# A change to a kernel

A Trainium2 kernel in raw Bass. Each change is traced through the code before it is run; then its result is given, and at the end why.

## The inputs

From the reference program:

~~~python
kernel_name = 'mk_xattn_seq_d4_seqx_r4_0c6d8c'
~~~

The reference program's inputs, by name, type and shape:

~~~text
x: float32 [2, 1024, 256]
ctx_1024: float32 [2, 77, 256]
mask_1xS2_bf0: bool [1, 77]
L0_xattn_norm1_scale: float32 [256]
L0_xattn_norm2_scale: float32 [256]
L0_xattn_Wq: float32 [256, 256]
L0_xattn_bq: float32 [256]
L0_xattn_Wk: float32 [256, 256]
L0_xattn_bk: float32 [256]
L0_xattn_Wv: float32 [256, 256]
L0_xattn_bv: float32 [256]
L0_xattn_Wz: float32 [256, 256]
L0_xattn_bz: float32 [256]
L0_xattn_Wgz: float32 [256, 256]
L0_xattn_bgz: float32 [256]
L0_xattn_Wgh: float32 [256, 256]
L0_xattn_bgh: float32 [256]
L0_xattn_Wg1: float32 [256, 64]
L0_xattn_bg1: float32 [64]
L0_xattn_Wg2: float32 [64, 256]
L0_xattn_bg2: float32 [256]
L0_xattn_Wgc1: float32 [256, 64]
L0_xattn_bgc1: float32 [64]
L0_xattn_Wgc2: float32 [64, 256]
L0_xattn_bgc2: float32 [256]
L0_xattn_Awq: float32 [256, 256]
L0_xattn_abq: float32 [256]
L0_xattn_Awk: float32 [256, 256]
L0_xattn_abk: float32 [256]
L0_xattn_Awv: float32 [256, 256]
L0_xattn_abv: float32 [256]
L0_xattn_Awo: float32 [256, 256]
L0_xattn_abo: float32 [256]
L0_xattn_Wf1: float32 [256, 1024]
L0_xattn_bf1: float32 [1024]
L0_xattn_Wf2: float32 [1024, 256]
L0_xattn_bf2: float32 [256]
L1_xattn_norm1_w: float32 [256]
L1_xattn_norm1_b: float32 [256]
L1_xattn_norm2_w: float32 [256]
L1_xattn_norm2_b: float32 [256]
L1_xattn_norm3_w: float32 [256]
L1_xattn_norm3_b: float32 [256]
L1_xattn_gamma1: float32 [256]
L1_xattn_gamma2: float32 [256]
L1_xattn_fc1_w: float32 [4, 256]
L1_xattn_fc1_b: float32 [4]
L1_xattn_fc2_w: float32 [256, 4]
L1_xattn_fc2_b: float32 [256]
L2_xattn_Wq: float32 [256, 256]
L2_xattn_bq: float32 [256]
L2_xattn_Wk: float32 [256, 256]
L2_xattn_bk: float32 [256]
L2_xattn_Wv: float32 [256, 256]
L2_xattn_bv: float32 [256]
L2_xattn_Wo: float32 [256, 256]
L2_xattn_ln_gamma: float32 [256]
L2_xattn_ln_beta: float32 [256]
L3_xattn_m_norm_w: float32 [256]
L3_xattn_in_proj_w: float32 [256, 1288]
L3_xattn_conv_w: float32 [768, 4]
L3_xattn_conv_b: float32 [768]
L3_xattn_dt_bias: float32 [8]
L3_xattn_A_log: float32 [8]
L3_xattn_D_skip: float32 [8]
L3_xattn_gnorm_w: float32 [512]
L3_xattn_out_proj_w: float32 [512, 256]
L3_xattn_ca_ln_w: float32 [256]
L3_xattn_ca_ln_b: float32 [256]
L3_xattn_Wq: float32 [256, 256]
L3_xattn_Wk: float32 [256, 256]
L3_xattn_Wv: float32 [256, 256]
L3_xattn_Wo: float32 [256, 256]
~~~

## The kernel

This version passes the check below. Parts that the changes do not touch are left out, as marked.

~~~python
from contextlib import ExitStack
import numpy as np
import concourse.bass as bass
from concourse import mybir
F32 = mybir.dt.float32
BF16 = mybir.dt.bfloat16
I32 = mybir.dt.int32
U8 = mybir.dt.uint8
ALU = mybir.AluOpType
ACT = mybir.ActivationFunctionType
AX = mybir.AxisListType
P = 128
B, S, D, M = 2, 1024, 256, 77
DC = D // P
T = 512
J = S // T
SUB = T // P
SLOTS = 8
ROWC = -(-SLOTS * M // P)
HALF = 4 * M
FF = 1024
DQ = D // 4
DI, DS, HM, PD = 512, 128, 8, 64
XBC = (DI + 2 * DS) // P
TAPS = 4
HEADS0, HEADS2, HEADS3 = 8, 16, 8
SWEEPS_BF, SWEEPS_F = 2, 3
FALLBACK_TEST = ALU.is_lt
TOL = 2.0 ** -20
def layout():
    vec, at = {}, 0
# ... lines 32 to 54 left out
CONST = {"ident": (0, 128), "mean": (128, 256), "last": (256, 384), "m32": (384, 388), "m16": (388, 396),
         "future": (396, 524), "ones": (524, 652), "eps6": (652, 653), "eps5": (653, 654), "den": (654, 660), "neg": (660, 661)}
NCONST = 661
# ... lines 58 to 60 left out
    def put(name, v):
        c[:, CONST[name][0]:CONST[name][1]] = v
# ... lines 63 to 82 left out
def xattn_stack_kernel(nc, xT, ctxT, mask, vecs, m0, m1, m2, rows6, consts, rowconsts, outT):
    vcol, nvec, mats, sizes = layout()
    with ExitStack() as ctx:
        def sb(name, shape, dt=F32):
            return ctx.enter_context(nc.sbuf_tensor(name, shape, dt))
        sems = {}
        SHARED = (
# ... lines 90 to 105 left out
        before, home = {}, {}
# ... lines 107 to 111 left out
        STARTED = {"vector": ("opg", "x1", "x3", "x4", "y", "xh"), "gpsimd": ("dx",)}
# ... lines 113 to 115 left out
        def begin(eng, engine):
            for name in STARTED[engine]:
                eng.sem_inc(sem(name), 1)
        def sem(name):
            name = home.get(name, name)
            if name not in sems:
                sems[name] = ctx.enter_context(nc.semaphore(name))
            return sems[name]
        def after(name, n):
            return sem(name), n + before.get(name, 0)
        X = sb("X", [P, DC, B, S])
        CX = sb("CX", [P, DC, B * M])
        CN = sb("CN", [P, NCONST])
        RC = sb("RC", [8, HM * P + T])
        VC = sb("VC", [P, nvec])
        WA = sb("WA", [P, sizes[0]])
        WB = sb("WB", [P, sizes[2]])
        R6 = WA[0:6, sizes[1]:sizes[1] + 5 * D].rearrange("p (a n) -> p a n", a=5)
        KB = sb("KB", [P, B, 2, 2 * HALF])
        VB = sb("VB", [P, B, 2, 6, P])
        VS = sb("VS", [M, B, D])
        CB = sb("CB", [P, 32])
        MX = sb("MX", [P, B, 2, SLOTS])
        IR = sb("IR", [P, B * J, SUB])
        RS = sb("RS", [P, B, 2, SLOTS])
        ARENA = 26640
        AR = sb("AR", [P, ARENA])
        ps = ctx.enter_context(nc.psum_tensor("ps", [P, 8, 512], F32))
        def cn(name, rows=P):
            return CN[0:rows, CONST[name][0]:CONST[name][1]]
        def v(name, k=0):
            return VC[:, vcol[name][0] + k:vcol[name][0] + k + 1]
        def w(name, chunks):
            which, lo, hi = mats[name]
            return (WA, WA, WB)[which][:, lo:hi].rearrange("p (c n) -> p c n", c=chunks)
        class Carver:
            def __init__(self, at=0):
                self.at = at
            def take(self, *shape, parts=P):
                n = int(np.prod(shape))
                a = AR[0:parts, self.at:self.at + n]
                self.at += n
                assert self.at <= ARENA, self.at
                if len(shape) == 1:
                    return a
                names = "abcdef"[:len(shape)]
                pat = "p (" + " ".join(names) + ") -> p " + " ".join(names)
                return a.rearrange(pat, **{k: s for k, s in zip(names[:-1], shape[:-1])})
        c1 = Carver()
        XN = c1.take(DC, B, S)
        H = c1.take(DC, B, J, T + 1)
        lower = c1.at
        Z = c1.take(DC, B, S)
        ZG = c1.take(DC, B, S)
        OPG = c1.take(DC, B, S)
        sweeps_at = c1.at
        UG = [[c1.take(T) for _ in range(DC)] for _ in range(B)]
        GZ = [[c1.take(T) for _ in range(DC)] for _ in range(B)]
        AA = [[c1.take(T) for _ in range(DC)] for _ in range(B)]
        HB = VB[:, :, :, :, :].rearrange("p a b c d -> p (a b c d)")[:, 0:DC * B * J * (T + 2) // 2].bitcast(BF16).rearrange(
            "p (c b j s) -> p c b j s", c=DC, b=B, j=J)
        WGB = KB[:, :, :, :].rearrange("p a b c -> p (a b c)")[:, 0:DC * D // 2].bitcast(BF16).rearrange(
            "p (c n) -> p c n", c=DC)
        OKC = sb("OKC", [P, 8])
        TOT = sb("TOT", [1, 4])
        FLAG = sb("FLAG", [1, 4], I32)
        UX = sb("UX", [P, 4, DC, B])
        c1b = Carver(sweeps_at)
        SQ = [c1b.take(DC, T) for _ in range(B)]
        RT = [c1b.take(T) for _ in range(B)]
        GG = [c1b.take(T) for _ in range(B)]
        UNITS = range(B * J)
# ... lines 188 to 190 left out
        GB = [c1c.take(DC, T) for _ in range(B)]
        assert c1c.at <= lower
        c3 = Carver(lower)
        QS = [c3.take(DC, T) for _ in range(B)]
        PT = [c3.take(6, T) for _ in range(B)]
        ST = [c3.take(DC, T) for _ in range(B)]
        PF = [[c3.take(ROWC * P) for _ in range(2)] for _ in range(B)]
        PR = [[PF[b][k][:, 0:SLOTS * M].rearrange("p (h m) -> p h m", h=SLOTS) for k in range(2)] for b in range(B)]
        XC = [c3.take(DC, T) for _ in range(B)]
        RTB = [c3.take(T) for _ in range(B)]
        FH = [[QS[b][:, k, :] if k < 2 else PT[b][:, k - 2, :] for k in range(8)] for b in range(B)]
        c4 = Carver(c3.at)
        NX = c4.take(DC, B * M)
        NXS = c4.take(DC, B * M)
        NF = c4.take(B, 4)
        FT6 = c4.take(DC, 6)
        ET6 = c4.take(DC, 6)
        UT = c4.take(B, SUB * J, 8)
        MN = c4.take(B, SUB * J, 4)
        MB = c4.take(B * SUB * J * 2).bitcast(BF16).rearrange("p (b t k) -> p b t k", b=B, t=SUB * J)
        MR = c4.take(B, SUB * J)
# ... lines 212 to 217 left out
        GS = c4r.take(8)
        U5 = c4r.take(B, S)
        UP = c4r.take(3 * B * S // 2).bitcast(BF16).rearrange("p (k b s) -> p k b s", k=3, b=B)
        ROWS1 = 9 * 6
        flat = VB[:, :, :, :, :].rearrange("p a b c d -> p (a b c d)")
        YP = flat[:, 0:3 * B * S // 2].bitcast(BF16).rearrange("p (k b s) -> p k b s", k=3, b=B)
        flat = KB[:, :, :, :].rearrange("p a b c -> p (a b c)")
        US = flat[:, 0:B * S // 2].bitcast(BF16).rearrange("p (b s) -> p b s", b=B)
        YS = flat[:, B * S // 2:B * S].bitcast(BF16).rearrange("p (b s) -> p b s", b=B)
# ... lines 227 to 234 left out
        UR = WU1
        WU = [ST[b][:, 0, :] for b in range(B)]
        RM = [ST[b][:, 1, :] for b in range(B)]
        c7 = Carver(0)
        XBW = XBC * (T + TAPS - 1)
        xb = [c7.take(XBW) for _ in range(B)]
        XB = [a.rearrange("p (c n) -> p c n", c=XBC) for a in xb]
        CV = [c7.take(XBC, T) for _ in range(B)]
        ZS = [c7.take(SUB, DI) for _ in range(B)]
        LAM = [c7.take(T) for _ in range(B)]
        ROWS = [c7.take(T) for _ in range(B)]
        LNG = [c7.take(T) for _ in range(B)]
        RB = [c7.take(HM, P) for _ in range(B)]
        BT = [c7.take(224) for _ in range(B)]
        STATE = [c7.take(DI) for _ in range(B)]
        HIST = [c7.take(XBC, TAPS - 1) for _ in range(B)]
        XN3 = [c7.take(DC, T) for _ in range(B)]
        YT = [c7.take(DI) for _ in range(B)]
        IDB = c7.take(P // 2).bitcast(BF16)
        FUTB = c7.take(P // 2).bitcast(BF16)
        SSQ = c7.take(B, SUB)
        SSR = c7.take(B, SUB)
        EEN = c7.take(B, HM)
        SQ7 = [CV[b][:, 0:2, :] for b in range(B)]
        RT7 = [CV[b][:, 2, :] for b in range(B)]
        ET = YT
        DM = [xb[b][:, 0:1024].rearrange("p (h n) -> p h n", h=HM) for b in range(B)]
        XTK = [xb[b][:, 1024:1536] for b in range(B)]
        DTX = [xb[b][:, 1536:2048] for b in range(B)]
        WX = [xb[b][:, 2048:2560] for b in range(B)]
        SE = [xb[b][:, 2560:3072] for b in range(B)]
        TOT6 = sb("TOT6", [6, 2])
        MKU = sb("MKU", [P, -(-M // 4)], I32)
        KEEP = sb("KEEP", [P, M])
        NEG3 = sb("NEG3", [3, HALF], BF16)
        ONESB = sb("ONESB", [3, P], BF16)
        class Chain:
            PER = 160
            def __init__(self, eng, name):
                self.eng, self.sem, self.base, self.n, self.j = eng, sem(name), 0, 0, 0
            def link(self, ins):
                self.n += 1
                ins.then_inc(self.sem, 1)
                self.eng.wait_ge(self.sem, self.j * self.PER + (self.base + self.n))
            def enter(self, j):
                self.base += self.n
                self.n, self.j = 0, j
            def turn(self):
                assert self.n < self.PER, self.n
                self.eng.sem_inc(self.sem, self.PER - self.n)
            def leave(self, trips):
                self.base += self.PER * trips
                self.n, self.j = 0, 0
        def mm(out, lhsT, rhs, first=True, last=True):
            return nc.tensor.matmul(out, lhsT, rhs, start=first, stop=last)
        def nk(j, per, k):
            return j * per + (k + 1)
        def n2(j, b):
            return nk(j, B, b)
        def tj(j):
            return bass.ds(j * T, T)
        def feat(w_, c, mo):
            return w_[:, c, mo * P:(mo + 1) * P]
        def bc(a, n, axis):
            a = a.unsqueeze(axis)
            shape = list(a.shape)
            shape[axis] = n
            return a.broadcast_to(shape)
        def bank(b, k):
            return ps[:, 4 * b + k, :]
        def bank1(q, k):
            return ps[:, 2 * q + k, :]
        def part_of(q):
            return q % B, slice(q // B * T, (q // B + 1) * T)
        BS = range(B)
        vidx = {"CQb": 0, "gcb": 2, "zgb": 3, "xob": 5, "q3b": 7, "A": 9}
        def cb(name, k=0):
            return CB[:, vidx[name] + k:vidx[name] + k + 1]
        CQ = w("WqT", 2)
        CG = w("WkT", 2)
        NORMS = {"r1": 0, "r2": B * J, "l1": 2 * B * J, "x3": 3 * B * J, "r3": 4 * B * J, "l3": 5 * B * J}
        CENTRED = {"l1": 0, "x3": B * J, "l3": 2 * B * J}
        DIAGS = {"r1": 0, "r2": B * J, "l1": 2 * B * J, "den": 4 * B * J, "x3": 4 * B * J + 2 * B, "r3": 5 * B * J + 2 * B, "l3": 6 * B * J + 2 * B}
        RT_OF = {"r1": RTR1, "r2": RTB, "l1": RT1, "x3": RTB, "r3": RT7, "l3": RTB}
        LAYER = {"a0": 0, "a2": 1, "a3": 2}
        STEPS = {"a0": 0, "a2": 8 * J, "a3": 24 * J}
        CHUNKS = {"a0": 0, "a2": 4 * J, "a3": 8 * J}
        def spread_pe(to, diag, width=T, rows=P):
            return mm(to[0:rows, 0:width], cn("ones")[:, 0:rows], diag[:, 0:width])
        def diagonal(diag, col):
            nc.vector.tensor_tensor(diag.rearrange("p (k n) -> p k n", k=SUB), bc(cn("ident"), SUB, 1), bc(col, P, 2), ALU.mult).then_inc(sem("diag"), 1)
        def norm_pe(pe, p, j, sq, mean, units=BS, at=bank):
# ... lines 327 to 338 left out
        def norm_act(act, p, j, src, sq, eps, mean, xc=None, units=BS, at=bank):
            for b in units:
                if mean:
                    act.wait_ge(*after("norm_xc", CENTRED[p] + n2(j, b)))
                nc.scalar.activation(sq[b][:, :, :], xc[b] if mean else src(b), ACT.Square).then_inc(sem("norm_sq"), 1)
            for b in units:
                act.wait_ge(*after("norm_ms", NORMS[p] + n2(j, b)))
                nc.scalar.activation(IR[:, b, :], at(b, 1)[:, 0:SUB], ACT.Sqrt, bias=cn(eps)).then_inc(sem("norm_rt"), 1)
        def norm_dve(dve, ch, p, j, src, rt, out, mean, xc=None, sq=None, units=BS, at=bank):
            if mean:
                for b in units:
                    nc.vector.tensor_tensor(sq[b][:, 0, :], src(b)[:, 0], src(b)[:, 1], ALU.add).then_inc(sem("norm_sum"), 1)
                for b in units:
                    dve.wait_ge(*after("norm_mean", CENTRED[p] + n2(j, b)))
                    nc.vector.tensor_tensor(xc[b], src(b), bc(at(b, 0), DC, 1), ALU.subtract).then_inc(sem("norm_xc"), 1)
            for b in units:
                dve.wait_ge(*after("norm_sq", NORMS[p] + n2(j, b)))
                nc.vector.tensor_tensor(sq[b][:, 0], sq[b][:, 0], sq[b][:, 1], ALU.add).then_inc(sem("norm_sqs"), 1)
            for b in units:
                dve.wait_ge(*after("norm_rt", NORMS[p] + n2(j, b)))
                ch.link(nc.vector.reciprocal(IR[:, b, :], IR[:, b, :]))
                diagonal(rt[b], IR[:, b, :])
            for b in units:
                dve.wait_ge(*after("norm_r", NORMS[p] + n2(j, b)))
                nc.vector.tensor_tensor(out(b), xc[b] if mean else src(b), bc(at(b, 1), DC, 1), ALU.mult).then_inc(sem("norm_xn"), 1)
        def prep_pe(pe, p, wk, wv):
            for g in range(2):
                for c in range(DC):
                    last = mm(ps[:, g, 0:B * M], feat(wk, c, g), CX[:, c, :], c == 0, c == DC - 1)
                last.then_inc(sem("kv_kp"), 1)
            for b in BS:
                for c in range(DC):
                    last = mm(ps[0:M, 2, b * D:(b + 1) * D], CX[:, c, b * M:(b + 1) * M], wv[:, c, :], c == 0, c == DC - 1)
            last.then_inc(sem("kv_vp"), 1)
        def prep_act(act, p):
            act.wait_ge(*after("kv_vp", LAYER[p] + 1))
            nc.scalar.activation(VS[:, :, :].rearrange("m b n -> m (b n)"), ps[0:M, 2, :], ACT.Copy).then_inc(sem("kv_vs"), 1)
        def prep_dve(dve, ch, p, bias, hg, masked=False):
            for g in range(2):
                dve.wait_ge(*after("kv_kp", 2 * LAYER[p] + g + 1))
                for b in BS:
                    out = KB[:, b, g, 0:hg * M].rearrange("p (h m) -> p h m", h=hg)
                    ins = nc.vector.scalar_tensor_tensor(out=out, in0=bc(ps[:, g, b * M:(b + 1) * M], hg, 1), scalar=v(bias, g) if bias else 0.0,
                                                         in1=bc(cn("m32" if hg == 4 else "m16"), M, 2), op0=ALU.add, op1=ALU.mult)
                    if masked:
                        ch.link(ins)
                        ins = nc.vector.tensor_tensor(out, out, bc(KEEP[:, :], hg, 1), ALU.mult)
                    ins.then_inc(sem("kv_kb"), 1)
        def prep_sp(sp, p, hg):
            sp.wait_ge(*after("kv_vz", LAYER[p] + 1))
            sp.wait_ge(*after("kv_vs", LAYER[p] + 1))
            width = P // hg
            for head, m, k, chunk, part in pieces(hg):
                g = head // hg
                for b in BS:
                    sp.dma_start(VB[part:part + k, b, g, chunk, head % hg * width:(head % hg + 1) * width],
                                 VS[m:m + k, b, head * width:(head + 1) * width]).then_inc(sem("kv_vb"), 16)
        def pieces(hg):
            out = []
            for head in range(2 * hg):
                m = 0
                while m < M:
                    chunk, part = divmod(M * (head % SLOTS) + m, P)
                    k = min(M - m, P - part)
                    out.append((head, m, k, chunk, part))
                    m += k
            return out
        def steps(units):
            return [(u, s, b) for u in range(units) for s in range(SUB) for b in BS]
        def attn_pe(pe, p, j, units, masked=False):
            seq = steps(units)
            per = len(seq)
            pe.wait_ge(*after("kv_kb", 4 * (LAYER[p] + 1)))
            done = [0, 0]
            for n in range(per + 2):
                if n < per:
                    u, s, b = seq[n]
                    pe.wait_ge(*after("att_q", CHUNKS[p] + nk(j, 4, 2 * b + 1)))
                    if n >= 2:
                        pe.wait_ge(*after("att_ex", STEPS[p] + nk(j, per, n - 2)))
                    for half in range(2):
                        chunk = half if units == 1 else u
                        cols = slice(0, HALF) if units == 1 else slice(half * HALF, (half + 1) * HALF)
                        last = mm(bank(b, half)[:, 0:HALF], QS[b][:, chunk, s * P:(s + 1) * P], KB[:, b, chunk, cols], True, not masked)
                        if masked:
                            last = mm(bank(b, half)[:, 0:HALF], ONESB[0:3, :], NEG3[0:3, :], False, True)
                    last.then_inc(sem("att_sc"), 1)
                if n >= 2:
                    u, s, b = seq[n - 2]
                    pe.wait_ge(*after("att_pn", STEPS[p] + nk(j, per, n - 2)))
                    if n >= 4:
                        pe.wait_ge(*after("att_ta", STEPS[p] + nk(j, per, n - 4)))
                    if done[b]:
                        pe.wait_ge(*after("att_ctx", CHUNKS[p] + nk(j, 4, ctx_at(units, done[b] - 1, b))))
                    flat = PF[b][((n - 2) // 2) % 2]
                    for k in range(ROWC):
                        last = nc.tensor.transpose(bank(b, 2 + k // 4)[:, (k % 4) * P:(k % 4 + 1) * P], flat[:, k * P:(k + 1) * P], cn("ident"))
                    last.then_inc(sem("att_tr"), 1)
                    if s == SUB - 1:
                        pe.wait_ge(*after("att_ta", STEPS[p] + nk(j, per, n - 2)))
                        if not any(done):
                            pe.wait_ge(*after("kv_vb", 16 * sum(B * len(pieces(h)) for h in (4, 8, 4)[:LAYER[p] + 1])))
                        for g in range(2 if units == 1 else 1):
                            chunks = range(HALF * g // P, (HALF * (g + 1) - 1) // P + 1) if units == 1 else range(ROWC)
                            for k in chunks:
                                last = mm(bank(b, 2 + g), VB[:, b, g if units == 1 else u, k, :], PT[b][:, k, :], k == chunks[0], k == chunks[-1])
                            last.then_inc(sem("att_pv"), 1)
                            done[b] += 1
        def ctx_at(units, k, b):
            return 2 * b + k if units == 1 else 2 * k + b
        def attn_act(act, p, j, units, bias):
            seq = steps(units)
            per = len(seq)
            done = [0, 0]
            for n in range(per + 2):
                if n < per:
                    u, s, b = seq[n]
                    k = (n // 2) % 2
                    pr = PR[b][k]
                    act.wait_ge(*after("att_mx", STEPS[p] + nk(j, per, n)))
                    for h in range(4, SLOTS):
                        nc.scalar.activation(pr[:, h, 0:M], bank(b, 1)[:, (h - 4) * M:(h - 3) * M], ACT.Exp, bias=MX[:, b, k, h:h + 1],
                                             accum_out=RS[:, b, k, h:h + 1])
                    act.wait_ge(*after("att_sh", STEPS[p] + nk(j, per, n)))
                    nc.scalar.activation(pr[:, 0:4, 0:M], pr[:, 0:4, 0:M], ACT.Exp).then_inc(sem("att_ex"), 1)
                if n >= 2:
                    u, s, b = seq[n - 2]
                    act.wait_ge(*after("att_tr", STEPS[p] + nk(j, per, n - 2)))
                    tr = ps[:, 4 * b + 2:4 * b + 4, :].rearrange("p g (k t) -> p (g k) t", k=4)
                    nc.scalar.activation(PT[b][:, 0:ROWC, s * P:(s + 1) * P], tr[:, 0:ROWC, :], ACT.Copy).then_inc(sem("att_ta"), 1)
                    if s == SUB - 1:
                        for g in range(2 if units == 1 else 1):
                            at = ctx_at(units, done[b], b)
                            act.wait_ge(*after("att_pv", CHUNKS[p] + nk(j, 4, at)))
                            if bias:
                                nc.scalar.activation(ST[b][:, done[b], :], bank(b, 2 + g), ACT.Identity, bias=v(bias, done[b])).then_inc(sem("att_ctx"), 1)
                            else:
                                nc.scalar.activation(ST[b][:, done[b], :], bank(b, 2 + g), ACT.Copy).then_inc(sem("att_ctx"), 1)
                            done[b] += 1
        def attn_dve(dve, ch, p, j, units):
            seq = steps(units)
            per = len(seq)
            for n in range(per + 1):
                if n < per:
                    u, s, b = seq[n]
                    k = (n // 2) % 2
                    pr = PR[b][k]
                    sc = ps[:, 4 * b:4 * b + 2, 0:HALF].rearrange("p g (h m) -> p g h m", h=4)
                    pr4 = pr.rearrange("p (g h) m -> p g h m", g=2)[:, :, :, 0:M]
                    mx = MX[:, b, k, :].rearrange("p (g h) -> p g h", g=2)
                    dve.wait_ge(*after("att_sc", STEPS[p] + nk(j, per, n)))
                    nc.vector.tensor_reduce(mx, sc, AX.X, ALU.max, negate=True).then_inc(sem("att_mx"), 1)
                    dve.wait_ge(*after("att_mx", STEPS[p] + nk(j, per, n)))
                    nc.vector.tensor_tensor(pr4[:, 0], sc[:, 0], bc(mx[:, 0], M, 2), ALU.add).then_inc(sem("att_sh"), 1)
                if 1 <= n <= per:
                    b = seq[n - 1][2]
                    k = ((n - 1) // 2) % 2
                    dve.wait_ge(*after("att_ex", STEPS[p] + nk(j, per, n - 1)))
                    ch.link(nc.vector.tensor_reduce(RS[:, b, k, 0:4], PR[b][k][:, 0:4, 0:M], AX.X, ALU.add))
                    nc.vector.reciprocal(RS[:, b, k, :], RS[:, b, k, :]).then_inc(sem("att_ri"), 1)
        def attn_pool(pool, p, j, units):
            seq = steps(units)
            per = len(seq)
            for n, (u, s, b) in enumerate(seq):
                k = (n // 2) % 2
                pr = PR[b][k][:, :, 0:M]
                pool.wait_ge(*after("att_ri", STEPS[p] + nk(j, per, n)))
                nc.gpsimd.tensor_tensor(pr, pr, bc(RS[:, b, k, :], M, 2), ALU.mult).then_inc(sem("att_pn"), 1)
        def pool_takes(q, mo):
            return q % 2 == 1 and mo == 1
        def lin_pe(pe, sig, j, wname_or_ap, rhs, order, ready=None):
            for b in BS:
                if ready is not None:
                    ready(b)
                for mo in range(DC):
                    for c in range(DC):
                        last = mm(bank(b, order[mo]), feat(wname_or_ap, c, mo), rhs(b, c), c == 0, c == DC - 1)
                    last.then_inc(sem(sig), 1)
        block = ctx.enter_context(nc.Block())
        def xs(b, j):
            return X[:, :, b, tj(j)]
        @block.sync
        def _(sp):
            sp.dma_start(VC[:, :], vecs).then_inc(sem("ld_vec"), 16)
            sp.dma_start(CN[:, :], consts).then_inc(sem("ld_cn"), 16)
            sp.dma_start(CX[:, :, :].rearrange("p c n -> p (c n)"), ctxT).then_inc(sem("ld_cx"), 16)
            a, z_ = mats["WqT"][1], mats["Awo"][2]
            sp.dma_start(WA[:, a:z_], m0[:, a:z_]).then_inc(sem("ld_w0"), 16)
            sp.dma_start(WA[:, 0:a], m0[:, 0:a]).then_inc(sem("ld_kv0"), 16)
            sp.dma_start(WA[:, z_:sizes[0]], m0[:, z_:sizes[0]]).then_inc(sem("ld_ffn"), 16)
            sp.dma_start(RC[:, :], rowconsts).then_inc(sem("ld_rc"), 16)
            sp.dma_start(WB[:, :], m2).then_inc(sem("ld_w12"), 16)
            sp.dma_start(MKU[:, :], mask.broadcast_to([P, -(-M // 4)])).then_inc(sem("ld_mask"), 16)
            prep_sp(sp, "a0", 4)
            sp.wait_ge(*after("x1", B * J))
            sp.dma_start(WA[0:6, sizes[1]:sizes[1] + 5 * D], rows6).then_inc(sem("ld_r6"), 16)
            sp.dma_start(WA[:, 0:sizes[1]], m1).then_inc(sem("ld_w3"), 16)
            sp.wait_ge(*after("y1s", 1))
            sp.wait_ge(*after("u_low", B * J))
            sp.wait_ge(*after("y_low", B * J))
            for k in range(9):
                sp.dma_start(US[6 * k:6 * k + 6], UP[0:6, k // 3]).then_inc(sem("pairs"), 16)
                sp.dma_start(YS[6 * k:6 * k + 6], YP[0:6, k % 3]).then_inc(sem("pairs"), 16)
            sp.wait_ge(*after("mrow", B))
            sp.dma_start(US[ROWS1:ROWS1 + 3], MP3[0:3]).then_inc(sem("pairs"), 16)
            prep_sp(sp, "a2", 8)
            prep_sp(sp, "a3", 4)
            with sp.Fori(0, J) as j:
                for b in BS:
                    sp.wait_ge(*after("y", n2(j, b)))
                    sp.dma_start(outT[:, :, b, tj(j)], X[:, :, b, tj(j)]).then_inc(sem("st"), 16)
            sp.wait_ge(*after("st", 16 * B * J))
# ... lines 551 to 554 left out
            def products(j, factors):
                for q in range(2 * B):
                    jj, b = q // B, q % B
                    for mo in range(DC):
                        pool.wait_ge(*after("g", nk(j, 8, 2 * q + mo)))
                        if factors and pool_takes(q, mo):
                            pool.wait_ge(*after("h", nk(j, 8, 4 + 2 * q + mo)))
                            nc.gpsimd.tensor_tensor(AA[b][mo], OPG[:, mo, b, jj * T:(jj + 1) * T], UG[b][mo], ALU.subtract)
                        nc.gpsimd.tensor_tensor(GZ[b][mo], UG[b][mo], Z[:, mo, b, jj * T:(jj + 1) * T], ALU.mult).then_inc(sem("gz"), 1)
# ... lines 564 to 635 left out
        def _(pe):
# ... lines 637 to 681 left out
            def sweep(j, hin, wgt, rough=False):
                for q in range(2 * B):
                    jj, b = q // B, q % B
                    pe.wait_ge(*after("h", nk(j, 8, 2 * q + 1)))
                    for mo in range(DC):
                        for c in range(DC):
                            last = mm(bank(b, 2 * jj + mo), wgt[:, c, mo * P:(mo + 1) * P], hin[:, c, b, jj, 0:T], c == 0, c == DC - 1 and not rough)
                        if rough:
                            last = mm(bank(b, 2 * jj + mo), cn("ident"), ZG[:, mo, b, jj * T:(jj + 1) * T], False, True)
                        last.then_inc(sem("hm"), 1)
# ... lines 692 to 714 left out
            pe.wait_ge(*after("ld_ffn", 16))
            pe.wait_ge(*after("kv_kb", 4 * (LAYER["a0"] + 1)))
            pe.wait_ge(*after("kv_vs", LAYER["a0"] + 1))
            with pe.Fori(0, J) as j:
                pe.wait_ge(*after("x1", j * B))
                lin_pe(pe, "q0_mm", j, CQ, lambda b, c: XN[:, c, b, tj(j)], (0, 1))
                attn_pe(pe, "a0", j, 1)
                for b in BS:
                    pe.wait_ge(*after("att_ctx", CHUNKS["a0"] + nk(j, 4, 2 * b + 1)))
                    for mo in range(DC):
                        for c in range(DC):
                            mm(bank(b, mo), feat(w("Awo", 2), c, mo), ST[b][:, c, :], c == 0, False)
# ... lines 727 to 861 left out
            prep_pe(pe, "a2", w("Wk2", 2), w("Wv2", 2))
            pe.wait_ge(*after("kv_kb", 4 * (LAYER["a2"] + 1)))
            pe.wait_ge(*after("kv_vs", LAYER["a2"] + 1))
            with pe.Fori(0, J) as j:
                pe.wait_ge(*after("x3", j * 4))
                lin_pe(pe, "q2_mm", j, w("Wq2", 2), lambda b, c: X[:, c, b, tj(j)], (0, 1))
                attn_pe(pe, "a2", j, 2)
                for b in BS:
                    pe.wait_ge(*after("att_ctx", CHUNKS["a2"] + nk(j, 4, 2 + b)))
                    for mo in range(DC):
                        for c in range(DC):
                            last = mm(bank(b, mo), feat(w("Wo2", 2), c, mo), ST[b][:, c, :], c == 0, c == DC - 1)
# ... lines 874 to 885 left out
            pe.wait_ge(*after("q3w", 1))
            pe.wait_ge(*after("kv_kb", 4 * (LAYER["a3"] + 1)))
            pe.wait_ge(*after("kv_vs", LAYER["a3"] + 1))
            with pe.Fori(0, J) as j:
                pe.wait_ge(*after("x4", j * B))
# ... lines 891 to 940 left out
                        mm(bank(b, 1)[:, 384:392], cn("last"), BT[b][:, P + 32:P + 40]).then_inc(sem("een_mm"), 1)
# ... lines 942 to 977 left out
            with pe.Fori(0, J) as j:
# ... lines 979 to 981 left out
                for b in BS:
                    pe.wait_ge(*after("att_q", CHUNKS["a3"] + nk(j, 4, 2 * b + 1)))
                attn_pe(pe, "a3", j, 1, True)
                for b in BS:
                    pe.wait_ge(*after("att_ctx", CHUNKS["a3"] + nk(j, 4, 2 * b + 1)))
                    for mo in range(DC):
                        for c in range(DC):
                            last = mm(bank(b, mo), feat(w("Wo3", 2), c, mo), ST[b][:, c, :], c == 0, c == DC - 1)
                        last.then_inc(sem("y_mm3"), 1)
        @block.scalar
        def _(act):
# ... lines 993 to 996 left out
            with act.Fori(0, J) as j:
                act.wait_ge(*after("opg", j * B))
                for b in BS:
                    for mo in range(DC):
                        act.wait_ge(*after("z_mm", nk(j, 4, 2 * b + mo)))
                        nc.scalar.activation(Z[:, mo, b, tj(j)], bank(b, 2 + mo), ACT.Identity, bias=v("bz", mo)).then_inc(sem("z"), 1)
                act.wait_ge(*after("wready", 1))
                for b in BS:
                    act.wait_ge(*after("g_mm", n2(j, b)))
                    nc.scalar.activation(GG[b], bank(b, 1), ACT.Gelu_apprx_tanh, bias=cb("gcb")).then_inc(sem("gg"), 1)
                for b in BS:
                    for k, (dst, bias, to) in enumerate(((GB[b][:, 0], v("bg2", 0), 3), (GB[b][:, 1], v("bg2", 1), 1),
# ... lines 1009 to 1011 left out
            def gates(j, rough):
                for q in range(2 * B):
                    jj, b = q // B, q % B
                    for mo in range(DC):
                        if rough:
                            act.wait_ge(*after("hm", nk(j, 8, 2 * q + mo)))
                            act.wait_ge(*after("h", nk(j, 8, 4 + 2 * q + mo)))
                        else:
                            act.wait_ge(*after("u", nk(j - (SWEEPS_BF + 1), 8, 2 * q + mo)))
                        nc.scalar.activation(UG[b][mo], bank(b, 2 * jj + mo) if rough else UG[b][mo], ACT.Sigmoid).then_inc(sem("g"), 1)
# ... lines 1022 to 1045 left out
            with act.Fori(0, J) as j:
                act.wait_ge(*after("x1", j * B))
                for b in BS:
                    for mo in range(DC):
                        act.wait_ge(*after("q0_mm", nk(j, 4, 2 * b + mo)))
                        nc.scalar.activation(QS[b][:, mo, :], bank(b, mo), ACT.Identity, bias=cb("CQb", mo)).then_inc(sem("att_q"), 1)
                attn_act(act, "a0", j, 1, "abv0")
                for b in BS:
                    act.wait_ge(*after("xr", n2(j, b)))
                norm_act(act, "r2", j, lambda b: xs(b, j), ST, "eps6", False)
                for k in range(8):
                    for b in BS:
                        act.wait_ge(*after("f1_mm", nk(j, 16, 2 * k + b)))
                        nc.scalar.activation(FH[b][k], bank(b, k % 2), ACT.Gelu_apprx_tanh, bias=v("bf1", k)).then_inc(sem("ff"), 1)
            act.wait_ge(*after("cn_xc", 1))
            nc.scalar.activation(ST[0][:, :, 0:B * M], XC[0][:, :, 0:B * M], ACT.Square).then_inc(sem("cn_sq"), 1)
            act.wait_ge(*after("cn_ms", 1))
            nc.scalar.activation(RTB[0][:, 0:B * M], bank(0, 1)[:, 0:B * M], ACT.Sqrt, bias=cn("eps5")).then_inc(sem("cn_rt"), 1)
            for t, k in ((FT6, 2), (ET6, 3)):
                act.wait_ge(*after("s_mm", k - 1))
                nc.scalar.activation(t[:, :, :], ps[:, k, 0:16].rearrange("p (c n) -> p c n", c=DC)[:, :, 0:6], ACT.Copy).then_inc(sem("ft6"), 1)
            act.wait_ge(*after("g6_mm", 2))
            nc.scalar.activation(G6[0:6, 0:6], ps[0:6, 4, 0:6], ACT.Copy, scale=1.0 / D).then_inc(sem("g6"), 1)
            nc.scalar.activation(GS[0:6, 0:6], ps[0:6, 5, 0:6], ACT.Copy, scale=D ** -0.5).then_inc(sem("g6"), 1)
            act.wait_ge(*after("nf_mm", 1))
            nc.scalar.activation(NF[0:M, :, :], ps[0:M, 6, 0:16].rearrange("p (b n) -> p b n", b=B)[:, :, 0:4], ACT.Copy).then_inc(sem("nf"), 1)
            norm_act(act, "l1", 0, None, SQ1, "eps5", True, XC1, UNITS, bank1)
            for q in UNITS:
# ... lines 1074 to 1098 left out
            for q in UNITS:
                b, span = part_of(q)
                act.wait_ge(*after("ur", q + 1))
                nc.scalar.activation(UP[0:6, 1, b, span], UR[q][0:6, :], ACT.Copy).then_inc(sem("u_parts"), 1)
                act.wait_ge(*after("yr", q + 1))
                nc.scalar.activation(YP[0:6, 1, b, span], YR[q][0:6, :], ACT.Copy).then_inc(sem("y_parts"), 1)
            for b in BS:
                act.wait_ge(*after("mr_mm", b + 1))
                nc.scalar.activation(MP3[0:3, b, :], ps[0:3, 4 * b:4 * b + 2, :].rearrange("p k n -> p (k n)"), ACT.Copy).then_inc(sem("mrow"), 1)
            for half in range(2):
                for k in range(SUB * J):
# ... lines 1110 to 1114 left out
            with act.Fori(0, J) as j:
                act.wait_ge(*after("x3", j * 4))
                for b in BS:
                    for mo in range(DC):
                        act.wait_ge(*after("q2_mm", nk(j, 4, 2 * b + mo)))
                        nc.scalar.activation(QS[b][:, mo, :], bank(b, mo), ACT.Identity, bias=v("bq2", mo)).then_inc(sem("att_q"), 1)
                attn_act(act, "a2", j, 2, "bv2")
                norm_act(act, "x3", j, None, ST, "eps5", True, XC)
            prep_act(act, "a3")
            nc.scalar.activation(cb("A")[0:8], v("alog")[0:8], ACT.Exp).then_inc(sem("expa"), 1)
            with act.Fori(0, J) as j:
# ... lines 1126 to 1129 left out
                for b in BS:
                    act.wait_ge(*after("hx", n2(j, b)))
                    for k in range(XBC):
                        act.wait_ge(*after("xbc_mm", nk(j, 12, XBC * b + k)))
                        nc.scalar.activation(XB[b][:, k, TAPS - 1:], bank(b, k % 4), ACT.Copy).then_inc(sem("xbc"), 1)
                    for k in range(XBC):
                        act.wait_ge(*after("xbc", nk(j, 12, XBC * b + k)))
                        act.wait_ge(*after("norm_xn", NORMS["r3"] + n2(j, b)))
                        nc.scalar.activation(CV[b][:, k, :], XB[b][:, k, 0:T], ACT.Identity, bias=v("convb", k), scale=v("convw", 4 * k)).then_inc(sem("cv0"), 1)
                for b in BS:
                    act.wait_ge(*after("dt1", n2(j, b)))
# ... lines 1141 to 1158 left out
                for s in range(SUB):
                    for b in BS:
# ... lines 1161 to 1164 left out
                        act.wait_ge(*after("bt_mm", nk(j, 8, k)))
                        nc.scalar.activation(BT[b], bank(b, 1)[:, 0:224], ACT.Copy).then_inc(sem("bt"), 1)
                        act.wait_ge(*after("dmm", nk(j, 8, k)))
                        act.wait_ge(*after("cv", nk(j, 12, 11)))
                        nc.scalar.activation(DM[b], ps[:, 4 * b + 2:4 * b + 4, :].rearrange("p k (h n) -> p (k h) n", h=4), ACT.Exp).then_inc(sem("dme"), 1)
                for b in BS:
# ... lines 1171 to 1173 left out
                    act.wait_ge(*after("ssq", nk(j, 8, 4 * b + 3)))
                    nc.scalar.activation(SSR[:, b, :], SSQ[:, b, :], ACT.Sqrt, scale=1.0 / DI, bias=cn("eps5")).then_inc(sem("ssr"), 1)
                for b in BS:
                    for s in range(SUB):
                        act.wait_ge(*after("ut7_mm", nk(j, 8, 4 * b + s)))
                        nc.scalar.activation(CV[b][:, 0:4, s * P:(s + 1) * P], bank(b, s % 2).rearrange("p (c n) -> p c n", c=4), ACT.Copy).then_inc(sem("ut"), 1)
            with act.Fori(0, J) as j:
                act.wait_ge(*after("x4", B * J))
                act.wait_ge(*after("y", j * B))
                norm_act(act, "l3", j, None, ST, "eps5", True, XC)
                for b in BS:
                    for mo in range(DC):
                        act.wait_ge(*after("q3_mm", nk(j, 4, 2 * b + mo)))
                        nc.scalar.activation(QS[b][:, mo, :], bank(b, 2 + mo), ACT.Identity, bias=cb("q3b", mo)).then_inc(sem("att_q"), 1)
                attn_act(act, "a3", j, 1, None)
        @block.vector
        def _(dve):
            begin(dve, "vector")
# ... lines 1192 to 1198 left out
            TT, TS, STT = nc.vector.tensor_tensor, nc.vector.tensor_scalar, nc.vector.scalar_tensor_tensor
# ... lines 1200 to 1304 left out
            dve.wait_ge(*after("pr0", 4))
            with dve.Fori(0, J) as j:
                ch.enter(j)
                attn_dve(dve, ch, "a0", j, 1)
                for b in BS:
                    for mo in range(DC):
                        xd = X[:, mo, b, tj(j)]
                        dve.wait_ge(*after("xr_mm", nk(j, 4, 2 * b + mo)))
                        ch.link(STT(out=xd, in0=bank(b, mo), scalar=cb("xob", mo), in1=xd, op0=ALU.add, op1=ALU.add))
                        ins = TT(xd, xd, H[:, mo, b, bass.ds(j, 1), 1:T + 1].rearrange("p a n -> p (a n)"), ALU.add)
                    ins.then_inc(sem("xr"), 1)
                for b in BS:
                    dve.wait_ge(*after("xr", n2(j, b)))
                norm_dve(dve, ch, "r2", j, lambda b: xs(b, j), RTB, lambda b: XC[b], False, None, ST)
                for b in BS:
                    dve.wait_ge(*after("f2_mm", n2(j, b)))
                    for mo in range(DC):
                        xd = X[:, mo, b, tj(j)]
                        ins = STT(out=xd, in0=bank(b, 2 + mo), scalar=v("bf2", mo), in1=xd, op0=ALU.add, op1=ALU.add)
                    ins.then_inc(sem("x1"), 1)
                ch.turn()
            ch.leave(J)
# ... lines 1327 to 1420 left out
            prep_dve(dve, ch, "a2", "bk2", 8)
            with dve.Fori(0, J) as j:
                ch.enter(j)
                attn_dve(dve, ch, "a2", j, 2)
                for b in BS:
                    for mo in range(DC):
                        xd = X[:, mo, b, tj(j)]
# ... lines 1428 to 1456 left out
            ET_A = cb("A")[0:8]
# ... lines 1458 to 1465 left out
            with dve.Fori(0, J) as j:
# ... lines 1467 to 1471 left out
                def conv(b, ks):
                    for k in ks:
                        dve.wait_ge(*after("cv0", nk(j, 12, XBC * b + k)))
                        for tap in range(1, TAPS):
                            ins = STT(out=CV[b][:, k, :], in0=XB[b][:, k, tap:tap + T], scalar=v("convw", 4 * k + tap), in1=CV[b][:, k, :],
                                      op0=ALU.mult, op1=ALU.add)
                            if tap < TAPS - 1:
                                ch.link(ins)
                        ins.then_inc(sem("cv"), 1)
# ... lines 1481 to 1530 left out
                for b in BS:
                    dve.wait_ge(*after("ssr", n2(j, b)))
                    ch.link(nc.vector.reciprocal(SSR[:, b, :], SSR[:, b, :]))
                    ins = TT(ZS[b][:, :, :], ZS[b][:, :, :], bc(SSR[:, b, :], DI, 2), ALU.mult)
                    ins.then_inc(sem("yn"), 1)
                for b in BS:
                    for mo in range(DC):
                        xd = X[:, mo, b, tj(j)]
                        dve.wait_ge(*after("x4_mm", nk(j, 4, 2 * b + mo)))
                        ins = TT(xd, bank(b, 2 + mo), xd, ALU.add)
                    ins.then_inc(sem("x4"), 1)
                ch.turn()
            ch.leave(J)
            dve.wait_ge(*after("pr0", 8))
            dve.wait_ge(*after("x4", B * J))
            with dve.Fori(0, J) as j:
                ch.enter(j)
                norm_dve(dve, ch, "l3", j, lambda b: xs(b, j), RTB, lambda b: XC[b], True, XC, ST)
                attn_dve(dve, ch, "a3", j, 1)
                for b in BS:
                    for mo in range(DC):
                        xd = X[:, mo, b, tj(j)]
                        dve.wait_ge(*after("y_mm3", nk(j, 4, 2 * b + mo)))
                        ins = TT(xd, bank(b, mo), xd, ALU.add)
                    ins.then_inc(sem("y"), 1)
                ch.turn()
            ch.leave(J)
def pack_cols(a, n):
    out = np.zeros((n * P,), np.float32)
    a = np.asarray(a).reshape(-1)
    out[:a.size] = a
    return out.reshape(n, P).T
def kernel(**inputs):
# ... lines 1564 to 1568 left out
    f = np.float32
    def chunks(a):
        k, n = a.shape
        return a.reshape(k // P, P, n).transpose(1, 0, 2).reshape(P, -1)
    vecs = np.zeros((P, nvec), f)
    def put(name, a, n):
        vecs[:, vcol[name][0]:vcol[name][1]] = pack_cols(a, n)
# ... lines 1576 to 1593 left out
    def putm(name, a):
        which, lo, hi = mats[name]
        packs[which][:, lo:hi] = a
# ... lines 1597 to 1620 left out
    args = [nc.dram_tensor(f"in_{k}", a.shape, mybir.dt.from_np(a.dtype), kind="ExternalInput").ap() for k, a in arrays.items()]
    out = nc.dram_tensor("out", (P, DC, B, S), F32, kind="ExternalOutput").ap()
# ... lines 1623 to 1627 left out
~~~

## The check

Each version is built for the chip and then run in the instruction-level simulator with its race detector on. The run must end, and the outputs must be finite and agree with the reference within bounds. A version can fail by a data race, a semaphore race, a deadlock, NaN or inf, wrong values, a read of memory that it has not written, or a refusal by the build. The simulator fills memory that was never written with NaN and refuses most reads of bytes that still belong to an earlier tile.

## Change 1, to the kernel above

~~~diff
--- before.py
+++ after.py
@@ -409,8 +409,7 @@
             seq = steps(units)
             per = len(seq)
             pe.wait_ge(*after("kv_kb", 4 * (LAYER[p] + 1)))
-            done = [0, 0]
-            for n in range(per + 2):
+            for n in range(per + 3):
                 if n < per:
                     u, s, b = seq[n]
                     pe.wait_ge(*after("att_q", CHUNKS[p] + nk(j, 4, 2 * b + 1)))
@@ -423,33 +422,29 @@
                         if masked:
                             last = mm(bank(b, half)[:, 0:HALF], ONESB[0:3, :], NEG3[0:3, :], False, True)
                     last.then_inc(sem("att_sc"), 1)
-                if n >= 2:
+                if 2 <= n < per + 2:
                     u, s, b = seq[n - 2]
                     pe.wait_ge(*after("att_pn", STEPS[p] + nk(j, per, n - 2)))
                     if n >= 4:
-                        pe.wait_ge(*after("att_ta", STEPS[p] + nk(j, per, n - 4)))
-                    if done[b]:
-                        pe.wait_ge(*after("att_ctx", CHUNKS[p] + nk(j, 4, ctx_at(units, done[b] - 1, b))))
+                        pe.wait_ge(*after("att_ctx", STEPS[p] + nk(j, per, n - 4)))
                     flat = PF[b][((n - 2) // 2) % 2]
                     for k in range(ROWC):
                         last = nc.tensor.transpose(bank(b, 2 + k // 4)[:, (k % 4) * P:(k % 4 + 1) * P], flat[:, k * P:(k + 1) * P], cn("ident"))
                     last.then_inc(sem("att_tr"), 1)
-                    if s == SUB - 1:
-                        pe.wait_ge(*after("att_ta", STEPS[p] + nk(j, per, n - 2)))
-                        if not any(done):
-                            pe.wait_ge(*after("kv_vb", 16 * sum(B * len(pieces(h)) for h in (4, 8, 4)[:LAYER[p] + 1])))
-                        for g in range(2 if units == 1 else 1):
-                            chunks = range(HALF * g // P, (HALF * (g + 1) - 1) // P + 1) if units == 1 else range(ROWC)
-                            for k in chunks:
-                                last = mm(bank(b, 2 + g), VB[:, b, g if units == 1 else u, k, :], PT[b][:, k, :], k == chunks[0], k == chunks[-1])
-                            last.then_inc(sem("att_pv"), 1)
-                            done[b] += 1
-        def ctx_at(units, k, b):
-            return 2 * b + k if units == 1 else 2 * k + b
-        def attn_act(act, p, j, units, bias):
+                if n >= 3:
+                    u, s, b = seq[n - 3]
+                    if n == 3:
+                        pe.wait_ge(*after("kv_vb", 16 * sum(B * len(pieces(h)) for h in (4, 8, 4)[:LAYER[p] + 1])))
+                    pe.wait_ge(*after("att_ta", STEPS[p] + nk(j, per, n - 3)))
+                    for g in range(2 if units == 1 else 1):
+                        chunks = range(HALF * g // P, (HALF * (g + 1) - 1) // P + 1) if units == 1 else range(ROWC)
+                        for k in chunks:
+                            last = mm(bank(b, 3)[:, (1 + g) * P:(2 + g) * P], VB[:, b, g if units == 1 else u, k, :], PT[b][:, k, s * P:(s + 1) * P],
+                                      k == chunks[0], k == chunks[-1])
+                    last.then_inc(sem("att_pv"), 1)
+        def attn_act(act, p, j, units):
             seq = steps(units)
             per = len(seq)
-            done = [0, 0]
             for n in range(per + 2):
                 if n < per:
                     u, s, b = seq[n]
@@ -466,19 +461,19 @@
                     act.wait_ge(*after("att_tr", STEPS[p] + nk(j, per, n - 2)))
                     tr = ps[:, 4 * b + 2:4 * b + 4, :].rearrange("p g (k t) -> p (g k) t", k=4)
                     nc.scalar.activation(PT[b][:, 0:ROWC, s * P:(s + 1) * P], tr[:, 0:ROWC, :], ACT.Copy).then_inc(sem("att_ta"), 1)
-                    if s == SUB - 1:
-                        for g in range(2 if units == 1 else 1):
-                            at = ctx_at(units, done[b], b)
-                            act.wait_ge(*after("att_pv", CHUNKS[p] + nk(j, 4, at)))
-                            if bias:
-                                nc.scalar.activation(ST[b][:, done[b], :], bank(b, 2 + g), ACT.Identity, bias=v(bias, done[b])).then_inc(sem("att_ctx"), 1)
-                            else:
-                                nc.scalar.activation(ST[b][:, done[b], :], bank(b, 2 + g), ACT.Copy).then_inc(sem("att_ctx"), 1)
-                            done[b] += 1
-        def attn_dve(dve, ch, p, j, units):
+        def attn_dve(dve, ch, p, j, units, bias):
             seq = steps(units)
             per = len(seq)
-            for n in range(per + 1):
+            for n in range(per + 4):
+                if n >= 4:
+                    u, s, b = seq[n - 4]
+                    dve.wait_ge(*after("att_pv", STEPS[p] + nk(j, per, n - 4)))
+                    if bias is None:
+                        ins = nc.vector.tensor_copy(ST[b][:, :, s * P:(s + 1) * P], bank(b, 3)[:, P:3 * P].rearrange("p (g t) -> p g t", g=2))
+                    for g in range(2 if units == 1 else 1) if bias else ():
+                        c = g if units == 1 else u
+                        ins = nc.vector.tensor_scalar(ST[b][:, c, s * P:(s + 1) * P], bank(b, 3)[:, (1 + g) * P:(2 + g) * P], v(bias, c), None, ALU.add)
+                    ins.then_inc(sem("att_ctx"), 1)
                 if n < per:
                     u, s, b = seq[n]
                     k = (n // 2) % 2
@@ -720,7 +715,7 @@
                 lin_pe(pe, "q0_mm", j, CQ, lambda b, c: XN[:, c, b, tj(j)], (0, 1))
                 attn_pe(pe, "a0", j, 1)
                 for b in BS:
-                    pe.wait_ge(*after("att_ctx", CHUNKS["a0"] + nk(j, 4, 2 * b + 1)))
+                    pe.wait_ge(*after("att_ctx", STEPS["a0"] + nk(j, 8, 6 + b)))
                     for mo in range(DC):
                         for c in range(DC):
                             mm(bank(b, mo), feat(w("Awo", 2), c, mo), ST[b][:, c, :], c == 0, False)
@@ -867,7 +862,7 @@
                 lin_pe(pe, "q2_mm", j, w("Wq2", 2), lambda b, c: X[:, c, b, tj(j)], (0, 1))
                 attn_pe(pe, "a2", j, 2)
                 for b in BS:
-                    pe.wait_ge(*after("att_ctx", CHUNKS["a2"] + nk(j, 4, 2 + b)))
+                    pe.wait_ge(*after("att_ctx", STEPS["a2"] + nk(j, 16, 14 + b)))
                     for mo in range(DC):
                         for c in range(DC):
                             last = mm(bank(b, mo), feat(w("Wo2", 2), c, mo), ST[b][:, c, :], c == 0, c == DC - 1)
@@ -983,7 +978,7 @@
                     pe.wait_ge(*after("att_q", CHUNKS["a3"] + nk(j, 4, 2 * b + 1)))
                 attn_pe(pe, "a3", j, 1, True)
                 for b in BS:
-                    pe.wait_ge(*after("att_ctx", CHUNKS["a3"] + nk(j, 4, 2 * b + 1)))
+                    pe.wait_ge(*after("att_ctx", STEPS["a3"] + nk(j, 8, 6 + b)))
                     for mo in range(DC):
                         for c in range(DC):
                             last = mm(bank(b, mo), feat(w("Wo3", 2), c, mo), ST[b][:, c, :], c == 0, c == DC - 1)
@@ -1049,7 +1044,7 @@
                     for mo in range(DC):
                         act.wait_ge(*after("q0_mm", nk(j, 4, 2 * b + mo)))
                         nc.scalar.activation(QS[b][:, mo, :], bank(b, mo), ACT.Identity, bias=cb("CQb", mo)).then_inc(sem("att_q"), 1)
-                attn_act(act, "a0", j, 1, "abv0")
+                attn_act(act, "a0", j, 1)
                 for b in BS:
                     act.wait_ge(*after("xr", n2(j, b)))
                 norm_act(act, "r2", j, lambda b: xs(b, j), ST, "eps6", False)
@@ -1118,7 +1113,7 @@
                     for mo in range(DC):
                         act.wait_ge(*after("q2_mm", nk(j, 4, 2 * b + mo)))
                         nc.scalar.activation(QS[b][:, mo, :], bank(b, mo), ACT.Identity, bias=v("bq2", mo)).then_inc(sem("att_q"), 1)
-                attn_act(act, "a2", j, 2, "bv2")
+                attn_act(act, "a2", j, 2)
                 norm_act(act, "x3", j, None, ST, "eps5", True, XC)
             prep_act(act, "a3")
             nc.scalar.activation(cb("A")[0:8], v("alog")[0:8], ACT.Exp).then_inc(sem("expa"), 1)
@@ -1185,7 +1180,7 @@
                     for mo in range(DC):
                         act.wait_ge(*after("q3_mm", nk(j, 4, 2 * b + mo)))
                         nc.scalar.activation(QS[b][:, mo, :], bank(b, 2 + mo), ACT.Identity, bias=cb("q3b", mo)).then_inc(sem("att_q"), 1)
-                attn_act(act, "a3", j, 1, None)
+                attn_act(act, "a3", j, 1)
         @block.vector
         def _(dve):
             begin(dve, "vector")
@@ -1305,7 +1300,7 @@
             dve.wait_ge(*after("pr0", 4))
             with dve.Fori(0, J) as j:
                 ch.enter(j)
-                attn_dve(dve, ch, "a0", j, 1)
+                attn_dve(dve, ch, "a0", j, 1, "abv0")
                 for b in BS:
                     for mo in range(DC):
                         xd = X[:, mo, b, tj(j)]
@@ -1421,7 +1416,7 @@
             prep_dve(dve, ch, "a2", "bk2", 8)
             with dve.Fori(0, J) as j:
                 ch.enter(j)
-                attn_dve(dve, ch, "a2", j, 2)
+                attn_dve(dve, ch, "a2", j, 2, "bv2")
                 for b in BS:
                     for mo in range(DC):
                         xd = X[:, mo, b, tj(j)]
@@ -1546,7 +1541,7 @@
             with dve.Fori(0, J) as j:
                 ch.enter(j)
                 norm_dve(dve, ch, "l3", j, lambda b: xs(b, j), RTB, lambda b: XC[b], True, XC, ST)
-                attn_dve(dve, ch, "a3", j, 1)
+                attn_dve(dve, ch, "a3", j, 1, None)
                 for b in BS:
                     for mo in range(DC):
                         xd = X[:, mo, b, tj(j)]
~~~

### Trace

1. Hunks in order.
 - `attn_pe`: loop becomes `per + 3`. Transposes now wait `att_ctx` of step n-4. PV becomes one [128,128] product per step and g, written to `bank(b, 3)` columns 128:256 (g=0) and 256:384 (g=1), one `att_pv` per step.
 - `ctx_at` and the `done` counters go.
 - `attn_act`: loses the context copies into `ST` and its `bias` argument.
 - `attn_dve`: gains `bias`, loops to `per + 4`, copies the context of step n-4 into `ST[b]`, and increments `att_ctx`.
 - Three output-projection waits (a0, a2, a3) move from CHUNKS to STEPS counting.
 - Six call sites change arguments.

2. Columns and banks. ROWC = ceil(616/128) = 5. Transposes k=0..3 fill `bank(b, 2)`, and k=4 takes `bank(b, 3)` columns 0:128. PV ends at column 384 of 512, so nothing overlaps within a step. HALF = 308 gives g=0 chunks 0,1,2 and g=1 chunks 2,3,4; `VB[:, b, g, k, :]` and the chunk lists are unchanged, so each product is a 128-column slice of the old one.

3. Do the start flags in one bank destroy data? The Trainium skill's PSUM page says `first_mm` clears bits over the whole 2 KiB bank, not data, and that two groups open at once in the same bank × quadrant cannot both use `first_mm`. Here g=0 finishes its three matmuls before g=1 starts, and each transpose overwrites and is evacuated before PV begins. The g=0 data survives g=1's flag, so no partial sum is lost.

4. Can an engine touch `bank(b, 3)` while another does? For step m of one batch the order is: transposes, `att_tr`; ACT copies `tr[:, 0:ROWC, :]`, `att_ta`; PE waits `nk(j, per, n - 3)` on `att_ta`, then PV, `att_pv`; DVE waits `att_pv` of m, reads columns 128:384, `att_ctx`; PE's transposes of m+2, at n = m+4, wait `att_ctx` of n-4 = m. Step m+2 has the same batch because b alternates. The step between uses the other batch's banks.
 The removed `att_ta` wait on n-4 is implied, since PV m waited on it before `att_ctx` m could exist. Each pair of accesses is ordered.

5. First trips, where the `att_ctx` wait is absent (n=2,3). At j=0, `bank(b, 2)` and `bank(b, 3)` have no attention predecessor in this layer. At j=1 the previous last steps per-2 and per-1 were waited for by the projection: a0 waits `nk(j, 8, 6 + b)`, which is 7 and 8 at j=0, and 15 and 16 at j=1. Other users between, such as f2 in `bank(b, 2 + mo)`, are fenced by `x1`; a3's q products there are fenced by `att_q`, as printed. The start of a trip is covered.

6. Counts. J = 2. a0 makes 8 per trip, 16 in all, matching STEPS a2 = 8*J = 16. a2 makes 16 per trip, reaching 48 = 24*J = STEPS a3. a3 ends at 64. `att_q` stays on CHUNKS with four per trip. For a2, index 14 is (u=1, s=3, b=0) and 15 is b=1; DVE increments in loop order, so both u chunks are complete at that wait.

7. Shared semaphores: `before` and `home` come from omitted lines, so any sharing of `att_ctx` or `att_pv` is not printed. Both are used up to a3, the last layer, so a later tenant depending on their totals has no place to live. An earlier tenant's offset is unaffected by this larger total.

8. Does the lag make a cycle? DVE trip n waits `att_pv` n-4, made in PE trip n-1. That trip needs scores n-1, with `att_ex` n-3; `att_pn` n-3, from `att_ri` in DVE trip n-2; `att_ctx` n-5, from DVE trip n-1; and `att_ta` n-4, from ACT trip n-2. ACT trip n-2 needs `att_sh` n-2 from DVE trip n-2 and `att_tr` n-4 from PE trip n-2. All precede DVE trip n.
 First trips: DVE n=4 waits PV 0, PE trip 3, needing `att_pn` 1 and `att_ta` 0; DVE trips 0..3 suffice.
 Tail with per=8: PE n=8,9 transpose steps 6,7 and n=10 does PV 7. ACT runs n to 9 and emits `att_ta` 7. DVE n=8 does context 4 and then `att_ri` 7; n=9..11 do contexts 5,6,7. PE n=9 needs `att_pn` 7 and `att_ctx` 5, both available. No cycle at either end.

9. `ST` changes writer from ACT to DVE. Earlier use of those bytes: `c3` overlays `Z`, `UG` and others, and the norms use `ST` as `sq`. The first DVE write follows `att_pv` 0, which follows PE's own earlier work, ACT's `att_ex` and `att_ta`, and Pool's `att_pn`; hence prior ACT and Pool uses are behind it. The previous trip's PE reads of `ST` precede its later PV, and the Trainium skill's TensorE page says MATMULs complete in program order.
 Afterwards, ACT's Square into `ST` in a0 waits `xr`, which follows `xr_mm` and so the projection. In a2 DVE's own `norm_sum` into `ST` comes after the Wo2 products are consumed, and ACT's Square follows `norm_xc`. In a3 the next trip's l3 norm follows `y_mm3`. The lines between 1428 and 1456 are left out, but the engine order shown does not depend on them.

10. `PT` reuse. In a2 step m+8 rewrites the same s slice. ACT's copy waits `att_tr` m+8, issued well after PV m (PE trip m+3 against m+10). The FFN's `FH` overwrite follows `f1_mm`, also later on PE. `PF` reuse at m+4 follows scores m+4, later on PE than transposes m. Closed.

11. Operands. DVE takes one fp32 PSUM tensor and an SBUF [P,1] scalar, which the VectorE page allows. `tensor_copy` has [P,2,128] on both sides, covering both halves for a3. `v("abv0")` and `v("bv2")` lie in `VC`, filled whole by one DMA, and DVE already reads `v("bf2")` and `v("bk2")` there. Bias index c equals the old `done[b]`: g for units 1, u for units 2. `ins` is always set before `then_inc`; no chain link is added, so PER is untouched.

12. `kv_vb` at n==3 still precedes the first `VB` read, and its SP producer waits on nothing from these loops within the layer.

13. Weighing: no fault was found. The riskiest access is DVE's read of `bank(b, 3)` beside PE's next transposes into it, closed by `att_ctx` with `nk(j, per, n - 4)`. The remaining uncertainty is the omitted semaphore table. The forecast is a pass.

Verdict before the run: it passes the check (chance of passing: 88 in 100).

### Result

The version passed the check.

## Why change 1 passed

A near version failed with a data race:

~~~text
PsumBankConflict: PSUM bank conflict (core 0): DVE READ(ps) and the earlier PE WRITE(ps) both use PSUM bank 3, partitions 0-31, and nothing orders them: the earlier instruction is PE instruction #280 and engine DVE is only synchronized with PE instructions through #275.
Prior Instruction I-1133 :  PE Matmult out=[dt.float32@ps_set+1536:[[4096, 128], [1, 128]]] in=[dt.float32@CN_set:[[661, 128], [1, 128]], dt.float32@AR_set+19592:[[26640, 128], [1, 128]]] start_tensor_calc=True stop_tensor_calc=True is_transpose=True tile_size=(128, 128) tile_position=(0, 0)  update:S[att_tr]++1
[cut]
~~~

From that version to this one (the hunks that bear on the fault; 2 others are left out):

~~~diff
--- before.py
+++ after.py
@@ -427,5 +427,5 @@
                     pe.wait_ge(*after("att_pn", STEPS[p] + nk(j, per, n - 2)))
                     if n >= 4:
-                        pe.wait_ge(*after("att_ta", STEPS[p] + nk(j, per, n - 4)))
+                        pe.wait_ge(*after("att_ctx", STEPS[p] + nk(j, per, n - 4)))
                     flat = PF[b][((n - 2) // 2) % 2]
                     for k in range(ROWC):
@@ -437,6 +437,4 @@
                         pe.wait_ge(*after("kv_vb", 16 * sum(B * len(pieces(h)) for h in (4, 8, 4)[:LAYER[p] + 1])))
                     pe.wait_ge(*after("att_ta", STEPS[p] + nk(j, per, n - 3)))
-                    if n >= 5:
-                        pe.wait_ge(*after("att_ctx", STEPS[p] + nk(j, per, n - 5)))
                     for g in range(2 if units == 1 else 1):
                         chunks = range(HALF * g // P, (HALF * (g + 1) - 1) // P + 1) if units == 1 else range(ROWC)
~~~

The most fragile place is the context copy: DVE reads `bank(b, 3)` columns 128:384 while PE's fifth transpose for the same batch writes columns 0:128 of that bank. The columns are disjoint, but the message counts the bank. The PSUM page agrees: two engines on one bank and quadrant collide even at disjoint columns.

The line that keeps it right is `pe.wait_ge(*after("att_ctx", STEPS[p] + nk(j, per, n - 4)))`, placed before the transposes. Step m+2 transposes in PE trip m+4, so it waits for the copy of step m.

The near version waited there only for `att_ta` of n-4, which proves ACT's evacuation, not DVE's read. Its `att_ctx` wait of n-5 stood before the PV products, after the transposes had been issued. The message shows a transpose at `ps_set+1536`, and 3*512 = 1536 is `bank(0, 3)`, with DVE synchronized only through #275. The gap to #280 is five, which equals ROWC. The pair is in trip 4: PV of step 0 ends PE trip 3, then trip 4 issues the scores of step 4 and the transposes of step 2.

This version has the DVE block at the top of its trip; where the near version had it is not printed. The new wait orders the bank with the block in either place (the block at the end together with the new wait: not run).

On a chip. No chip run of this version is shown, and a pass in the simulator leaves that open.

The trace in hindsight. Step 4 decided it: the transposes of m+2 wait `att_ctx` of m. Steps 6 and 8 recount correctly: 16, 48 and 64, and the tail n=8 to 11.

Step 9 is imprecise (`c3` as a whole does overlay `Z` and `UG`, but the bytes of `ST` lie elsewhere) in "Earlier use of those bytes: `c3` overlays `Z`, `UG` and others". `QS` takes 2048 columns and `PT` 6144, so `ST` starts at `lower` + 8192, exactly where `OPG` starts after `Z` and `ZG` (4096 each). `ST` covers 2048 columns of `OPG`.

Step 7 guessed at the omitted `SHARED` table. Step 9's order in a2 between the Wo2 consumers and `norm_sum` rested on left-out lines. The pass settles both doubts for the simulator.

To carry over. When PSUM evacuation moves to another engine and a later matmul or transpose writes other columns of that bank, check that this write waits for the new reader's semaphore, not only for the earlier evacuation.
